# A change to a kernel

A Trainium2 kernel in raw Bass. Each change is traced through the code before it is run; then its result is given, and at the end why.

## The inputs

From the reference program:

~~~python
kernel_name = 'mk_flamingo_gated_d2_seqx_r8_3fe86b'
~~~

The reference program's inputs, by name, type and shape:

~~~text
x: float32 [16, 128, 256]
ctx_2048: float32 [16, 128, 256]
itok_BxS_0_1023: int32 [16, 128]
g_xattn: float32 [2]
g_ffn: float32 [2]
L0_xattn_ssm_kernel: float32 [16, 256]
L0_xattn_D: float32 [16]
L0_ffn_Wr: float32 [16, 256]
L0_ffn_bias: float32 [16]
L0_ffn_Wg: float32 [16, 256, 128]
L0_ffn_Wu: float32 [16, 256, 128]
L0_ffn_Wd: float32 [16, 128, 256]
L0_ffn_sWg: float32 [256, 128]
L0_ffn_sWu: float32 [256, 128]
L0_ffn_sWd: float32 [128, 256]
L1_xattn_W_kvc: float32 [256, 64]
L1_xattn_W_dq: float32 [256, 96]
L1_xattn_W_uq: float32 [96, 2048]
L1_xattn_W_qr: float32 [96, 1024]
L1_xattn_W_uk: float32 [64, 2048]
L1_xattn_W_kr: float32 [64, 64]
L1_xattn_W_uv: float32 [64, 2048]
L1_xattn_W_o: float32 [2048, 256]
L1_ffn_w1: float32 [682, 256]
L1_ffn_w3: float32 [682, 256]
L1_ffn_w2: float32 [256, 682]
~~~

## The kernel

This version passes the check below. Parts that the changes do not touch are left out, as marked.

~~~python
import concourse.bass as bass
from concourse import mybir
from contextlib import ExitStack
B, S, D = 16, 128, 256
NT = 16
DK = D // 128
E, I = 16, 128
NH0, HD0 = 16, 8
NB = 47
H, HD, KVC, QC, R = 16, 128, 64, 96, 64
HID = 682
NC = (HID + 127) // 128
LAST = HID - (NC - 1) * 128
NPAIR = HD0 * (HD0 + 1) // 2
PA = 21
PB = NPAIR - PA
LN_EPS = 1e-5
W_EPS = 1e-9
NEG = -1e30
LOOKBACK = 8
FFN_ROWS = (26, 27)
FFN_SCALE = 24
DVE_SUM = 256
EARLY = 10
UP_BANKS = ((0, 1), (3, 4))
DOWN_BANKS = ((2, 5), (0, 1), (3, 4), (6, 7))
PARTNER = [(i + 16) % 32 for i in range(32)]
SCALE = 1.0 / (HD + R) ** 0.5
C_ID, C_COS, C_SIN, C_K4 = 0, 128, 256, 384
C_TRI, C_THR, C_IOTA, C_BLK, C_UP = 512, 768, 784, 800, 800 + NB
C_J = C_UP + 128
C_B = C_J + HD0
C_TOK = C_B + B
NCF = C_TOK + NT
def flamingo_kernel(nc, x, ctxd, segT, gates, ssm, ssmD, WrT, rbias, Wg, Wu, Wd, sWg, sWu, sWd,
                    Wkvc, Wdq, WuqT, Wqr, WukT, Wkr, WuvT, Wo, w1T, w3T, w2T, constf, out):
    f32, bf16, i32, u32 = mybir.dt.float32, mybir.dt.bfloat16, mybir.dt.int32, mybir.dt.uint32
    ALU = mybir.AluOpType
    ACT = mybir.ActivationFunctionType
    AX = mybir.AxisListType.X
    def diag(d):
        return (d * HD0 - d * (d - 1) // 2) * B
    ctx = ExitStack()
    with ctx:
        def sb(name, shape, dt=f32):
            return ctx.enter_context(nc.sbuf_tensor(name, shape, dt))
        def sem(name):
            return ctx.enter_context(nc.semaphore(name))
# ... lines 49 to 54 left out
        X = sb("X", [128, NT, D])
        XN = sb("XN", [128, NT, D])
        CT = sb("CT", [128, DK, NT, 128])
        QT = sb("QT", [128, DK, NT, 128])
        WE = sb("WE", [128, (DK * E * 2 * I) + E * D])
        WGU = WE[:, 0:DK * E * 2 * I].rearrange("p (k e c) -> p k e c", k=DK, e=E)
        WD = WE[:, DK * E * 2 * I:].rearrange("p (e d) -> p e d", e=E)
# ... lines 62 to 67 left out
        WN = sb("WN", [QC, H // 2, 2, KVC])
        WRA = WE[0:QC, 9216:10240].rearrange("p (m a c) -> p m a c", m=H // 2, a=2)
        R2 = sb("R2", [128, 1536])
        CW = sb("CW", [128, H // 2, D])
        Wk2 = sb("Wk2", [128, DK, 2, KVC])
        Wkrs = sb("Wkrs", [KVC, R])
        Wdqs = sb("Wdqs", [128, DK, QC])
        st = sb("st", [128, NT, 6])
        mv = sb("mv", [128, NT, 2])
        rstd = sb("rstd", [128, NT])
        shift = sb("shift", [128, NT])
        mhalf = sb("mhalf", [128, NT])
        mone = sb("mone", [128, NT])
        second = sb("second", [128, NT])
        expsum = sb("expsum", [128, NT])
# ... lines 83 to 94 left out
        AR = sb("AR", [128, 15872])
        def ar(lo, n):
            return AR[:, lo:lo + n]
        T = ar(0, 4096).rearrange("p (h l) -> p h l", h=NH0)
# ... lines 99 to 105 left out
        RT = ar(6144, 2048)
        SG = 8192
# ... lines 108 to 129 left out
        Q = WE[:, 0:2048].rearrange("p (u h n) -> p u h n", u=2, h=2)
        P = WE[:, 2048:4096].rearrange("p (u i k) -> p u i k", u=2, i=8)
        PT = WE[:, 4096:6144].rearrange("p (u i k) -> p u i k", u=2, i=8)
        ra = WE[:, 6144:7168].rearrange("p (u n) -> p u n", u=2)
        rbm = WE[:, 7168:8192].rearrange("p (u n) -> p u n", u=2)
        CTf = CT[:, :, :, :].rearrange("p k t n -> p (k t n)")
        QTf = QT[:, :, :, :].rearrange("p k t n -> p (k t n)")
        OT = [v.rearrange("p (m b q) -> p m b q", m=H // 2, b=4) for v in (CTf, QTf)]
        xb = XNf[:, 0:1024].rearrange("p (b d) -> p b d", b=4)
        xbT = XNf[:, 1024:2048].rearrange("p (k n) -> p k n", k=DK)
        qc = [XNf[0:QC, 2048 + 512 * i:2560 + 512 * i] for i in range(2)]
# ... lines 141 to 157 left out
        rs = R2[:, 0:16].rearrange("p (u i) -> p u i", u=2)
        nm = R2[:, 16:32].rearrange("p (u i) -> p u i", u=2)
        ri = R2[:, 48:64].rearrange("p (u i) -> p u i", u=2)
        PSt = ctx.enter_context(nc.psum_tensor("PS", [128, 8, 512], f32))
        def bank(k, n=1):
            return PSt[:, k, :] if n == 1 else PSt[:, k:k + n, :]
        Xn = nc.dram_tensor("Xn", [NT * 128, D], f32, kind="Internal").ap()
        YG = nc.dram_tensor("YG", [NB * 128, D], f32, kind="Internal").ap()
        Z = nc.dram_tensor("Z", [NH0, 384], f32, kind="Internal").ap()
        Xm = nc.dram_tensor("Xm", [B, S, D], f32, kind="Internal").ap()
# ... lines 168 to 194 left out
        s.expsum = sem("expsum")
# ... lines 196 to 229 left out
        s.xn3_T = sem("xn3_T")
        s.qc_ready = sem("qc_ready")
        s.qc_sb = sem("qc_sb")
        s.proj_n = sem("proj_n")
        s.s_ready = sem("s_ready")
# ... lines 235 to 275 left out
        s.slots = sem("slots")
# ... lines 277 to 281 left out
        s.rope_read = sem("rope_read")
        s.proj = sem("proj")
        s.q_r = sem("q_r")
        s.p_norm = sem("p_norm")
        s.kr_w = sem("kr_w")
        s.kr_mul = sem("kr_mul")
        s.kr_ready = sem("kr_ready")
        s.xn4 = sem("xn4")
        s.split_lo = sem("split_lo")
        s.g_lo = sem("g_lo")
        s.mask = sem("mask")
        s.kr_sb = sem("kr_sb")
        s.scale_sb = sem("scale_sb")
        s.ternary = sem("ternary")
        s.scale_r = sem("scale_r")
        s.w_last = sem("w_last")
# ... lines 298 to 304 left out
        s.ln3_stats = sem("ln3_stats")
        s.rstd3 = sem("rstd3")
        s.d_stats = sem("d_stats")
        s.rstd4 = sem("rstd4")
        s.rope_mul = sem("rope_mul")
# ... lines 310 to 312 left out
        gat = [sem(f"gat{i}") for i in range(4)]
        ctx_in = [s.ctx0, s.ctx1, s.ctx2, s.ctx3]
        x_in = [s.x0, s.x1, s.x2, s.x3]
        yg_out = [s.yg0, s.yg1, s.yg2, s.yg3]
        block = ctx.enter_context(nc.Block())
        @block.sync
        def _(sp):
            def rows_in(c):
                sp.dma_start(X[:, 4 * c:4 * c + 4, :], x[:, 4 * c:4 * c + 4, :]).then_inc(x_in[c], 16)
            def context_in(c):
                sp.dma_start(CT[:, :, 4 * c:4 * c + 4, :], ctxd[:, :, 4 * c:4 * c + 4, :]).then_inc(ctx_in[c], 16)
            def toeplitz_in(c):
                src = bass.AP(Z.tensor, 384 * 4 * c, [[1, 128], [384, 4], [1, 256]])
                sp.dma_start(T[:, 4 * c:4 * c + 4, :], src).then_inc(toep[c], 16)
            sp.dma_start(dsb[:, :], ssmD.unsqueeze(1)).then_inc(s.ssm, 16)
            sp.wait_ge(s.zk_set, 1)
            sp.dma_start(zk[:, 127:383], ssm).then_inc(s.ssm, 16)
# ... lines 330 to 392 left out
        def _(act):
            act.dma_start(CT[:, :, 0:4, :], ctxd[:, :, 0:4, :]).then_inc(ctx_in[0], 16)
            act.dma_start(gt[:, :], gates.unsqueeze(0).to_broadcast([128, 4])).then_inc(s.small, 16)
            def normalise(t, signal):
                nc.scalar.activation(XN[:, t, :], X[:, t, :], ACT.Identity, bias=shift[:, t:t + 1],
                                     scale=rstd[:, t:t + 1]).then_inc(signal, 1)
            def squares(h):
                act.wait_ge(ctx_in[h // 4], 16)
                if h >= 2:
                    act.wait_ge(s.y_ready, h - 1)
                nc.scalar.activation(kv[:, h % 2, :, 0:HD0 * B], CT[:, :, h, :], ACT.Square).then_inc(s.kv_sq, 1)
# ... lines 404 to 419 left out
            def shared_parts(g):
                act.wait_ge(s.sh_up, g + 1)
                nc.scalar.activation(shs[:, g, :], bank(UP_BANKS[g % 2][0]), ACT.Silu)
                if g >= 2:
                    act.wait_ge(s.sh_h, g - 1)
                nc.scalar.activation(shu[:, g % 2, :], bank(UP_BANKS[g % 2][1]), ACT.Copy).then_inc(s.sh_copied, 1)
# ... lines 426 to 445 left out
            L = RT[:, 0:256]
            nc.scalar.activation(second[:, :], second[:, :], ACT.Exp)
            nc.scalar.activation(L, L, ACT.Exp).then_inc(s.exp_r, 1)
            for g in range(1, 4):
                shared_parts(g)
            for n in range(NB + 4):
                if n < NB:
# ... lines 453 to 455 left out
                    nc.scalar.activation(xgT[:, n % 2, :, :], bank(n % 2)[:, 0:256].rearrange("p (k t) -> p k t", k=DK),
                                         ACT.Copy).then_inc(s.xg_T, 1)
                m = n - 1
                if 0 <= m < NB:
# ... lines 460 to 467 left out
            def latent(g, c):
                if c < 2:
                    act.wait_ge(s.xn3_xp, 2 * g + c + 1)
                    nc.scalar.activation(xbT[:, :, c * 256:(c + 1) * 256], bank(4 if g else 4 + c).rearrange("p (k n) -> p k n", k=DK),
                                         ACT.Copy).then_inc(s.xn3_T, 1)
                else:
                    act.wait_ge(s.qc_ready, g + 1)
                    nc.scalar.activation(qc[g % 2], bank(4 if g else 6)[0:QC, :], ACT.Copy).then_inc(s.qc_sb, 1)
            def q_nope(u):
                act.wait_ge(s.proj_n, u + 1)
                if u >= 2:
                    act.wait_ge(s.s_ready, 2 * u - 2)
                nc.scalar.activation(Q[0:64, u % 2, 0, :], bank(2)[0:64, :], ACT.Copy)
                nc.scalar.activation(Q[64:128, u % 2, 1, :], bank(2)[64:128, :], ACT.Copy).then_inc(s.q_n, 1)
            act.wait_ge(s.ab_w, 8 * 16)
            nc.scalar.activation(Wkrs[:, :], Wkrs[:, :], ACT.Copy, scale=SCALE).then_inc(s.kr_w, 1)
            for c in range(4):
                act.wait_ge(s.kc_ready, c + 1)
                nc.scalar.activation(K01[0:64, :, 32 * c:32 * c + 32].rearrange("p b s -> p s b"),
                                     bank(c % 2)[0:64, :].rearrange("p (s b) -> p s b", b=B), ACT.Copy).then_inc(s.kc_sb, 1)
            for c in range(2):
                act.wait_ge(s.ab_ready, c + 1)
                nc.scalar.activation(WN[:, 4 * c:4 * c + 4, :, :], bank(4 + c)[0:QC, :].rearrange("p (m a c) -> p m a c", a=2, c=KVC),
                                     ACT.Copy, scale=SCALE).then_inc(s.ab_sb, 1)
            for c in range(4):
                act.wait_ge(s.cw_ready, c + 1)
                nc.scalar.activation(CW[:, 2 * c:2 * c + 2, :], bank(6 + c % 2).rearrange("p (m d) -> p m d", m=2),
                                     ACT.Copy).then_inc(s.cw_sb, 1)
            for c in range(2):
                act.wait_ge(s.kt_ready, c + 1)
                nc.scalar.activation(KVr[:, 8 * c:8 * c + 8, :], bank(6 + c).rearrange("p (b c) -> p b c", b=8), ACT.Copy).then_inc(s.kt_sb, 1)
            def split_rows(g, t):
                act.wait_ge(s.xn4_xp, 2 * g + t + 1)
                if g >= 2:
                    act.wait_ge(s.up_ready, NC * (g - 1))
                nc.scalar.activation(xp[g % 2][0][:, :, t * 256:(t + 1) * 256],
                                     bank(t if g else 4).rearrange("p (k n) -> p k n", k=DK), ACT.Copy).then_inc(s.split_hi, 1)
            for c in range(3):
                latent(0, c)
# ... lines 507 to 558 left out
        def _(pe):
# ... lines 560 to 562 left out
            def transpose_rows(u):
                pe.wait_ge(s.xn1, 2 * u + 2)
                if u >= 2:
                    pe.wait_ge(s.x_T, u - 1)
                for t in range(2):
                    for k in range(DK):
                        ins = tr(bank(6 + u % 2)[:, (2 * t + k) * 128:(2 * t + k + 1) * 128],
                                 XN[:, 2 * u + t, k * 128:(k + 1) * 128], ident)
                ins.then_inc(s.x_xp, 1)
# ... lines 572 to 606 left out
            def shared_up(g, c):
                if g >= 2:
                    pe.wait_ge(s.sh_copied, g - 1)
                for k in range(DK):
                    ins = mm(bank(UP_BANKS[g % 2][c]), sWgu[:, k, c, :], QT[:, k, 4 * g:4 * g + 4, :].rearrange("p t n -> p (t n)"),
                             start=(k == 0), stop=(k == DK - 1))
                if c:
                    ins.then_inc(s.sh_up, 1)
            def logits(lo, hi):
                for t in range(lo, hi):
                    for k in range(DK):
                        ins = mm(bank(2)[:, t * E:(t + 1) * E], QT[:, k, t, :], Wr[:, k, :], start=(k == 0), stop=(k == DK - 1))
                return ins
# ... lines 620 to 631 left out
            def shared_down(g):
                pe.wait_ge(s.sh_h, g + 1)
                for t in range(4):
                    ins = mm(bank(DOWN_BANKS[g][t // 2])[:, (t % 2) * 256:(t % 2 + 1) * 256], shs[:, g, t * 128:(t + 1) * 128], sWdn[:, :],
                             start=True, stop=True)
                ins.then_inc(s.sh_dn, 1)
            def turn_rows(t, b3, lo):
                for k in range(DK):
                    ins = tr(bank(b3)[:, lo + k * 128:lo + (k + 1) * 128], XN[:, t, k * 128:(k + 1) * 128], ident)
                return ins
# ... lines 642 to 687 left out
            def spread():
                pe.wait_ge(s.spread, 1)
                pe.wait_ge(s.h_ready, NB)
                for v in range(4):
                    ins = mm(bank(3)[:, v * B:(v + 1) * B], SP4[:, v, :], cf[:, C_B:C_B + B], start=True, stop=True)
                ins.then_inc(s.spread_ps, 1)
# ... lines 694 to 696 left out
            for n in range(NB + 3):
# ... lines 698 to 727 left out
                if 0 <= m < NB:
# ... lines 729 to 733 left out
                    mm(bank(6 + m % 2)[:, 0:D], hT[:, m % 2, :], WD[:, bass.ds(experts.pop(m), 1), :].rearrange("p e d -> p (e d)"),
                       start=True, stop=True).then_inc(s.y_blk, 1)
            spread()
            LATENT = (2, 4, 5)
            def latent(g, c):
                if g >= 2:
                    pe.wait_ge(s.res3, 8 * (g - 1) + LATENT[c] - 9)
                elif g == 1 and c == 0:
                    pe.wait_ge(s.qc_sb, 1)
                if c < 2:
                    pe.wait_ge(s.xn3, 4 * g + 2 * c + 2)
                    if c and g:
                        pe.wait_ge(s.xn3_T, 2 * g + c)
                    elif g:
                        pe.wait_ge(s.qc_ready, g)
                    for b in range(2):
                        for k in range(DK):
                            ins = tr(bank(4 if g else 4 + c)[:, k * 256 + b * 128:k * 256 + (b + 1) * 128], xb[:, 2 * c + b, k * 128:(k + 1) * 128], ident)
                    ins.then_inc(s.xn3_xp, 1)
                elif g == 0:
                    for n in range(2):
                        pe.wait_ge(s.xn3_T, n + 1)
                        for k in range(DK):
                            ins = mm(bank(6)[0:QC, n * 256:(n + 1) * 256], Wdqs[:, k, :], xbT[:, k, n * 256:(n + 1) * 256],
                                     start=(k == 0), stop=(k == DK - 1))
                    ins.then_inc(s.qc_ready, 1)
                else:
                    pe.wait_ge(s.xn3_T, 2 * g + 2)
                    for k in range(DK):
                        ins = mm(bank(4)[0:QC, :], Wdqs[:, k, :], xbT[:, k, :], start=(k == 0), stop=(k == DK - 1))
                    ins.then_inc(s.qc_ready, 1)
            def project(u):
                g, m = u // 8, u % 8
                if m == 0:
                    pe.wait_ge(s.qc_sb, g + 1)
                if u:
                    pe.wait_ge(s.q_n, u)
                    mm(bank(2), WN[:, m, :, :].rearrange("p a c -> p (a c)"), qc[g % 2], start=True, stop=True).then_inc(s.proj_n, 1)
                    pe.wait_ge(s.rope_read, u)
                mm(bank(3), WRA[:, m, :, :].rearrange("p a c -> p (a c)"), qc[g % 2], start=True, stop=True).then_inc(s.proj, 1)
                if u == 0:
                    mm(bank(2), WN[:, m, :, :].rearrange("p a c -> p (a c)"), qc[g % 2], start=True, stop=True).then_inc(s.proj_n, 1)
            def scores(u):
                g = u // 8
                pe.wait_ge(s.q_n, u + 1)
                for a, keys in enumerate((K01, K10)):
                    pe.wait_ge(s.q_r, 2 * u + a + 1)
                    if u >= 1:
                        pe.wait_ge(s.exp_done, 2 * u - 1 + a)
                    mm(bank(a), identb, maskb[:, 4 * g:4 * g + 4, :].rearrange("p b k -> p (b k)"), start=True, stop=False)
                    for b in range(4):
                        ins = mm(bank(a)[:, b * 128:(b + 1) * 128], Q[:, u % 2, a, b * 128:(b + 1) * 128], keys[:, 4 * g + b, :],
                                 start=False, stop=(b == 3))
                    ins.then_inc(s.s_ready, 1)
            def transpose_probs(u):
                pe.wait_ge(s.p_norm, u + 1)
                if u >= 1:
                    pe.wait_ge(s.pt_sb, u)
                for i in range(8):
                    ins = tr(bank(5 + i // 4)[:, (i % 4) * 128:(i % 4 + 1) * 128], P[:, u % 2, i, :], ident)
                ins.then_inc(s.p_xp, 1)
            def attend(u):
                g = u // 8
                pe.wait_ge(s.pt_sb, u + 1)
                if u >= 1:
                    pe.wait_ge(s.ot_ready, u)
                for b in range(4):
                    for a in range(2):
                        ins = mm(bank(7)[64 * a:64 * a + 64, b * 128:(b + 1) * 128], KVr[:, 4 * g + b, :], PT[:, u % 2, 4 * a + b, :],
                                 start=True, stop=True)
                ins.then_inc(s.pv_ready, 1)
            def out_piece(i, b3):
                g, b, half = i // 8, i % 8 // 2, i % 2
                pe.wait_ge(s.ot_ready, 8 * (g + 1))
                for m in range(H // 2):
                    ins = mm(bank(b3)[:, 0:128], OT[g % 2][:, m, b, :], CW[:, m, half * 128:(half + 1) * 128],
                             start=(m == 0), stop=(m == H // 2 - 1))
                ins.then_inc(s.op_ready, 1)
            def keys_rope(c):
                for half in range(2):
                    b = 8 * c + 4 * half
                    ins = mm(bank(c)[64 * half:64 * half + 64, :], Wkrs[:, :], K01[0:64, b:b + 4, :].rearrange("p b s -> p (b s)"),
                             start=True, stop=True)
                ins.then_inc(s.kr_ready, 1)
# ... lines 818 to 852 left out
            def rows(g, t):
                pe.wait_ge(s.xn4, 4 * g + 2 * t + 2)
                if g >= 2:
                    pe.wait_ge(s.split_lo, 2 * (g - 1) + t + 1)
                for b in range(2):
                    for k in range(DK):
                        ins = tr(bank(t if g else 4)[:, k * 256 + b * 128:k * 256 + (b + 1) * 128], x3n[:, 2 * t + b, k * 128:(k + 1) * 128], ident)
                ins.then_inc(s.xn4_xp, 1)
# ... lines 861 to 878 left out
            def down(g, b):
                pe.wait_ge(s.g_lo, NC * (g + 1))
                if g == 0 and b < 2:
                    pe.wait_ge(s.res3, 31 + b)
                else:
                    pe.wait_ge(s.yout, 4 * g + b - 1)
                for c in range(NC):
                    m = min(128, HID - c * 128)
                    for q, part in enumerate(gs[g % 2]):
                        ins = mm(bank(6 + b % 2)[:, 0:D], part[0:m, c, b * 128:(b + 1) * 128], w2q[0:m, c, :],
                                 start=(c == 0 and q == 0), stop=(c == NC - 1 and q == 1))
                ins.then_inc(s.dn_ready, 1)
            pe.wait_ge(s.ab_sb, 2)
            pe.wait_ge(s.kt_sb, 2)
            for c in range(3):
                latent(0, c)
            pe.wait_ge(s.qr_w, 16)
            project(0)
            project(1)
            pe.wait_ge(s.mask, 4)
            pe.wait_ge(s.kr_sb, 1)
            pe.wait_ge(s.kr_mul, 2)
            for u in range(34):
                g, m = u // 8, u % 8
                if u == 16:
                    pe.wait_ge(s.kr_sb, 2)
                if u < 32:
                    scores(u)
                if u + 2 < 32:
# ... lines 908 to 910 left out
                if u >= 10:
                    v = u - 1
                    if v // 8 < 3 and v % 8 in LATENT[0:2]:
                        pe.wait_ge(s.xn3_T, 2 * (v // 8 + 1) + LATENT.index(v % 8) + 1)
                    elif v // 8 < 3 and v % 8 == LATENT[2]:
                        pe.wait_ge(s.qc_sb, v // 8 + 2)
                    elif v == FFN_SCALE:
                        pe.wait_ge(s.scale_sb, 1)
# ... lines 919 to 969 left out
        def _(pool):
# ... lines 971 to 974 left out
            nc.gpsimd.memset(onesf[:, :], 1.0).then_inc(s.memsets, 1)
            pool.wait_ge(s.memsets, 1)
            done = [0]
            def rsqrt(lo, n, wait, value, signal, shifted=False):
                pool.wait_ge(wait, value)
                nc.gpsimd.tensor_scalar(rstd[:, lo:lo + n], mv[:, lo:lo + n, 1], LN_EPS, None, ALU.add).then_inc(s.pool, 1)
                done[0] += 1
                pool.wait_ge(s.pool, done[0])
                ins = tt(rstd[:, lo:lo + n], rstd[:, lo:lo + n], mhalf[:, lo:lo + n], ALU.pow)
                if not shifted:
                    ins.then_inc(signal, 1)
                    return
                ins.then_inc(s.pool, 1)
                nc.gpsimd.tensor_scalar(shift[:, lo:lo + n], mv[:, lo:lo + n, 0], -1.0, None, ALU.mult).then_inc(s.pool, 1)
                done[0] += 2
                pool.wait_ge(s.pool, done[0])
                tt(shift[:, lo:lo + n], shift[:, lo:lo + n], rstd[:, lo:lo + n], ALU.mult).then_inc(signal, n)
            def products(h):
                pool.wait_ge(ctx_in[h // 4], 16)
                if h == 2:
                    pool.wait_ge(s.kv_first, 1)
                if h >= 2:
                    pool.wait_ge(s.y_ready, h - 1)
                for d in range(1, HD0):
                    n = (HD0 - d) * B
                    ins = tt(kv[:, h % 2, :, diag(d):diag(d) + n], CT[:, :, h, 0:n], CT[:, :, h, d * B:], ALU.mult)
                ins.then_inc(s.kv_ready, 1)
# ... lines 1002 to 1012 left out
            def shared_product(g):
                pool.wait_ge(s.sh_copied, g + 1)
                tt(shs[:, g, :], shs[:, g, :], shu[:, g % 2, :], ALU.mult).then_inc(s.sh_h, 1)
            def chained(ins):
                ins.then_inc(s.pool, 1)
                done[0] += 1
                pool.wait_ge(s.pool, done[0])
# ... lines 1020 to 1046 left out
            pool.wait_ge(s.slotsB, 1)
            def gather(b):
                if b >= 4:
                    pool.wait_ge(s.res2, b - 3)
                for q in range(2):
                    pool.indirect_dma_start(out=gb[:, b % 4, q, :], out_offset=None, in_=YG,
                                            in_offset=bass.IndirectOffsetOnAxis(ap=slotB[:, q, b:b + 1], axis=0)).then_inc(gat[b % 4], 16)
            for b in range(4):
                gather(b)
            for b in range(4):
                rsqrt(b, 1, s.ln3_stats, b + 1, s.rstd3)
            for u in range(32):
                v = u - 2
                if 0 <= v < 24 and v % 8 < 4:
                    b = 4 * (v // 8 + 1) + v % 8
                    rsqrt(b, 1, s.ln3_stats, b + 1, s.rstd3)
                    pool.wait_ge(s.rstd3, b + 1)
                if v in (17, 25):
                    rsqrt(v // 8 * 4 - 8, 4, s.d_stats, v // 8 - 1, s.rstd4)
                    pool.wait_ge(s.rstd4, v // 8 - 1)
                pool.wait_ge(s.rope_mul, u + 1)
                if 1 <= u < 25 and (u - 1) % 8 < 4:
                    b = 4 * ((u - 1) // 8 + 1) + (u - 1) % 8
                    pool.wait_ge(gat[b % 4], 32 * (b // 4 + 1))
                if u >= 2:
                    pool.wait_ge(s.s_ready, 2 * u)
                tt(Q[64:128, u % 2, 0, :], ra[64:128, u % 2, :], rbm[64:128, u % 2, :], ALU.add).then_inc(s.q_r, 1)
                pool.wait_ge(s.q_r, 2 * u + 1)
                tt(Q[0:64, u % 2, 1, :], ra[0:64, u % 2, :], rbm[0:64, u % 2, :], ALU.add).then_inc(s.q_r, 1)
                pool.wait_ge(s.q_r, 2 * u + 2)
                if 0 <= v + 2 < 24 and (v + 2) % 8 < 4:
                    gather(4 * ((v + 2) // 8 + 1) + (v + 2) % 8)
            rsqrt(8, 4, s.d_stats, 3, s.rstd4)
            rsqrt(12, 4, s.d_stats, 4, s.rstd4)
        @block.vector
        def _(dve):
# ... lines 1083 to 1087 left out
            def link(ins):
                steps[0] += 1
                ins.then_inc(s.dve, 1)
                dve.wait_ge(s.dve, steps[0])
            def stats(t, wait_last, signal):
                link(nc.vector.bn_stats(st[:, t, :], X[:, t, :]))
                ins = nc.vector.bn_aggr(mv[:, t, :], st[:, t, :])
                if signal is not None:
                    ins.then_inc(signal, 1)
            def normalise(t, dst):
                return ts(dst, X[:, t, :], mv[:, t, 0:1], rstd[:, t:t + 1], ALU.subtract, ALU.mult)
            def both(first, step, n):
                (part, parts), (half, halves) = first.ap[0], first.ap[1]
                return bass.AP(first.tensor, first.offset, [[part, parts], [half, halves], [step, 2], [1, n]])
            nc.vector.memset(zk[:, :], 0.0).then_inc(s.zk_set, 1)
            dve.wait_ge(s.ssm, 32)
            tt(zk[:, 127:128], zk[:, 127:128], dsb[:, :], ALU.add).then_inc(s.zk_d, 1)
            for c in range(4):
                dve.wait_ge(x_in[c], 16)
# ... lines 1107 to 1119 left out
            L = RT[:, 0:256].rearrange("p (t e) -> p t e", t=NT)
# ... lines 1121 to 1124 left out
            def biased(lo, hi):
                return tt(L[:, lo:hi, :], bank(2)[:, lo * E:hi * E].rearrange("p (t e) -> p t e", e=E),
                          rb[:, :].unsqueeze(1).to_broadcast([128, hi - lo, E]), ALU.add)
            def largest(lo, hi):
                for t in range(lo, hi):
                    ins = nc.vector.max(top[:, t, :], L[:, t, :])
                return ins
            def indices(lo, hi):
                for t in range(lo, hi):
                    ins = nc.vector.max_index(idx[:, t, :], top[:, t, :], L[:, t, :])
                return ins
            def onehots(lo, hi):
                link(nc.vector.tensor_copy(idf[:, :, lo:hi].rearrange("p v t -> p t v"), idx[:, lo:hi, 0:2]))
                for v in range(2):
                    ins = tt(oh[:, v, lo:hi, :], idf[:, v, lo:hi].unsqueeze(2).to_broadcast([128, hi - lo, E]),
                             cf[:, C_IOTA:C_IOTA + E].unsqueeze(1).to_broadcast([128, hi - lo, E]), ALU.is_equal)
                return ins
# ... lines 1142 to 1194 left out
            def ob(ap):
                return ap.unsqueeze(2).to_broadcast([128, 16, 16])
            def mb(ap):
                return ap.unsqueeze(1).to_broadcast([128, 16, 16])
# ... lines 1199 to 1235 left out
            def shared_residual(g):
                dve.wait_ge(s.sh_dn, g + 1)
                for c in range(2):
                    t = 4 * g + 2 * c
                    ins = stt(X[:, t:t + 2, :], bank(DOWN_BANKS[g][c]).rearrange("p (t d) -> p t d", t=2), tg[:, 2:3],
                              X[:, t:t + 2, :], ALU.mult, ALU.add)
                ins.then_inc(s.sh_res, 1)
# ... lines 1243 to 1253 left out
            def mask(c, step):
                d = R2[:, 0:512].rearrange("p (b k) -> p b k", b=4)
                if step == 0:
                    link(tt(d, cf[:, C_K4:C_K4 + 128].unsqueeze(1).to_broadcast([128, 4, 128]),
                            segf[:, 4 * c:4 * c + 4].unsqueeze(2).to_broadcast([128, 4, 128]), ALU.subtract))
                elif step == 1:
                    link(tt(d, d, d, ALU.mult))
                else:
                    ts(maskb[:, 4 * c:4 * c + 4, :], d, (LOOKBACK / 2.0) ** 2, NEG, ALU.is_gt, ALU.mult).then_inc(s.mask, 1)
                    dve.wait_ge(s.mask, c + 1)
# ... lines 1264 to 1285 left out
            def combine(b):
                dve.wait_ge(gat[b % 4], 32 * (b // 4 + 1))
                if b == 0:
                    dve.wait_ge(s.xin, 8 * 16)
                link(stt(X[:, b, :], gb[:, b % 4, 0, :], wcB[:, 0, b:b + 1], X[:, b, :], ALU.mult, ALU.add))
                stt(X[:, b, :], gb[:, b % 4, 1, :], wcB[:, 1, b:b + 1], X[:, b, :], ALU.mult, ALU.add).then_inc(s.res2, 1)
                dve.wait_ge(s.res2, b + 1)
                stats(b, None, s.ln3_stats)
            def row(b):
                dve.wait_ge(s.rstd3, b + 1)
                if b >= 4:
                    dve.wait_ge(s.xn3_xp, 2 * (b // 4))
                normalise(b, xb[:, b % 4, :]).then_inc(s.xn3, 1)
            def rope(u):
                dve.wait_ge(s.proj, u + 1)
                if u >= 2:
                    dve.wait_ge(s.q_r, 2 * u - 2)
                for dst, w in ((rbm, sinT), (ra, cosT)):
                    ins = tt(dst[:, u % 2, :].rearrange("p (b s) -> p b s", b=4), bank(3).rearrange("p (b s) -> p b s", b=4),
                             w.unsqueeze(1).to_broadcast([128, 4, 128]), ALU.mult)
                ins.then_inc(s.rope_read, 1)
                dve.wait_ge(s.rope_read, u + 1)
                nc.vector.stream_shuffle(rbm[:, u % 2, :], rbm[:, u % 2, :], PARTNER).then_inc(s.rope_mul, 1)
            def residual(i, b3):
                b, half = 4 * (i // 8) + i % 8 // 2, i % 2
                dve.wait_ge(s.op_ready, i + 1)
                x_ = X[:, b, half * 128:(half + 1) * 128]
                stt(x_, bank(b3)[:, 0:128], tg[:, 1:2], x_, ALU.mult, ALU.add).then_inc(s.res3, 1)
                if half:
                    dve.wait_ge(s.res3, i + 1)
                    stats(b, None, s.d_stats if b % 4 == 3 else None)
            sc = small[:, 40:43]
            def scales():
                dve.wait_ge(s.scale_r, 1)
                ts(sc, bank(4)[:, 0:3], 1.0 / (HID * D), None, ALU.mult).then_inc(s.scale_sb, 1)
                dve.wait_ge(s.scale_sb, 1)
                link(ts(small[:, 43:46], sc, 0.5, None, ALU.mult))
                link(ts(small[:, 46:49], sc, -0.5, None, ALU.mult))
                link(nc.vector.reciprocal(small[:, 50:51], sc[:, 0:1]))
                link(ts(small[:, 50:51], small[:, 50:51], 0.5, None, ALU.mult))
                link(tt(small[:, 49:50], sc[:, 0:1], sc[:, 1:2], ALU.mult))
                link(tt(small[:, 49:50], small[:, 49:50], sc[:, 2:3], ALU.mult))
                link(ts(small[:, 49:50], small[:, 49:50], tg[:, 3:4], 2.0, ALU.mult, ALU.mult))
            def ternary(i, half):
                w, q, n = ((w1f, w1q, DK * HID), (w3f, w3q, DK * HID), (w2f, w2q, NC * D))[i]
                w, q = w.rearrange("p k n -> p (k n)"), q.rearrange("p k n -> p (k n)")
                low = wtmp[:, 0:n]
                if not half:
                    link(ts(low, w, small[:, 46 + i:47 + i], None, ALU.is_lt))
                    return
                stt(q, w, small[:, 43 + i:44 + i], low, ALU.is_gt, ALU.subtract).then_inc(s.ternary, 1)
                dve.wait_ge(s.ternary, i + 1)
            turned = [R2[:, 64 + 512 * z:576 + 512 * z] for z in range(2)]
            def keys_turn(c):
                dve.wait_ge(s.kr_ready, c + 1)
                for z, w in enumerate((cosT, sinT)):
                    ins = tt(turned[z].rearrange("p (b s) -> p b s", b=4),
                             bank(c).rearrange("p (b s) -> p b s", b=4), w.unsqueeze(1).to_broadcast([128, 4, 128]), ALU.mult)
                ins.then_inc(s.kr_mul, 1)
                dve.wait_ge(s.kr_mul, c + 1)
                link(nc.vector.stream_shuffle(turned[1], turned[1], PARTNER))
            def keys_add(c, half):
                b, k = 8 * c + 4 * half, 64 * half
                for lo, dst in ((64, K01), (0, K10)):
                    ins = tt(dst[lo:lo + 64, b:b + 4, :].rearrange("p b s -> p (b s)"), turned[0][k:k + 64, :],
                             turned[1][k:k + 64, :], ALU.add)
                if half:
                    ins.then_inc(s.kr_sb, 1)
                    dve.wait_ge(s.kr_sb, c + 1)
            def rows(g):
                dve.wait_ge(s.rstd4, g + 1)
                if g >= 1:
                    dve.wait_ge(s.xn4_xp, 2 * g)
                for b in range(4):
                    normalise(4 * g + b, x3n[:, b, :]).then_inc(s.xn4, 1)
            def split_rows(g, t):
                h = slice(t * 256, (t + 1) * 256)
                dve.wait_ge(s.split_hi, 2 * g + t + 1)
                tt(xp[g % 2][1][:, :, h], bank(t if g else 4).rearrange("p (k n) -> p k n", k=DK), xp[g % 2][0][:, :, h],
                   ALU.subtract).then_inc(s.split_lo, 1)
            def output(g, b, b3):
                dve.wait_ge(s.dn_ready, 4 * g + b + 1)
                stt(X[:, 4 * g + b, :], bank(b3)[:, 0:D], small[:, 49:50], X[:, 4 * g + b, :], ALU.mult, ALU.add).then_inc(s.yout, 1)
            dve.wait_ge(s.spread_ps, 1)
            nc.vector.tensor_copy(slotB[:, :, :], bank(3)[:, 0:2 * B].rearrange("p (v b) -> p v b", v=2))
# ... lines 1371 to 1373 left out
                dve.wait_ge(s.kc_ready, c + 1)
                nc.vector.tensor_copy(K10[64:128, :, 32 * c:32 * c + 32].rearrange("p b s -> p s b"),
                                      bank(c % 2)[64:128, :].rearrange("p (s b) -> p s b", b=B)).then_inc(s.kc10_sb, 1)
            keys_turn(0)
            combine(0)
            keys_add(0, 0)
            combine(1)
            keys_add(0, 1)
            combine(2)
            combine(3)
            for b in range(4):
                row(b)
            keys_turn(1)
            keys_add(1, 0)
            keys_add(1, 1)
            rope(0)
            rope(1)
            for u in range(34):
                if u < 32:
                    for a in range(2):
                        h = slice(4 * a, 4 * a + 4)
                        dve.wait_ge(s.s_ready, 2 * u + a + 1)
                        red(nm[:, u % 2, h], bank(a).rearrange("p (i k) -> p i k", i=4), AX, ALU.max, negate=True).then_inc(s.max_ready, 1)
                if u < 24 and u % 8 < 4:
                    combine(4 * (u // 8 + 1) + u % 8)
                if u == FFN_SCALE + 1:
                    scales()
# ... lines 1401 to 1403 left out
                    row(4 * ((u - 1) // 8 + 1) + (u - 1) % 8)
                if u == FFN_ROWS[0] - 1:
                    rows(0)
                if u + 2 < 32:
                    rope(u + 2)
                if u < 32:
                    dve.wait_ge(s.exp_done, 2 * u + 2)
                    link(nc.vector.reciprocal(ri[:, u % 2, :], rs[:, u % 2, :]))
                    tt(P[:, u % 2], P[:, u % 2], ri[:, u % 2, :].unsqueeze(2).to_broadcast([128, 8, 128]), ALU.mult).then_inc(s.p_norm, 1)
                if u == 19:
                    nc.vector.memset(w2f[:, NC - 1, :], 0.0).then_inc(s.w_abs, 1)
# ... lines 1415 to 1443 left out
_OUT = (B, S, D)
def _rotation_order():
    import numpy as np
    r = np.arange(R)
    return r % 16 + 16 * (r // 32) + R // 2 * (r % 32 // 16)
# ... lines 1449 to 1453 left out
    half = R // 2
# ... lines 1455 to 1468 left out
def kernel(x, ctx_2048, itok_BxS_0_1023, g_xattn, g_ffn, L0_xattn_ssm_kernel, L0_xattn_D, L0_ffn_Wr, L0_ffn_bias,
# ... lines 1470 to 1476 left out
    def t(a):
        return np.ascontiguousarray(np.asarray(a).T)
    def tiles(a):
        return np.ascontiguousarray(np.asarray(a).reshape(B, NH0, HD0, D).transpose(2, 0, 1, 3)).reshape(128, NT, D)
    def back(a, axis):
        a = np.asarray(a)
        halves = a.reshape(a.shape[:axis] + (DK, 128) + a.shape[axis + 1:])
        return np.ascontiguousarray(np.flip(halves, axis + 1)).reshape(a.shape)
# ... lines 1485 to 1495 left out
    for name, a in given.items():
        a = np.ascontiguousarray(a)
        arrays[f"in_{name}"] = a
        args.append(nc.dram_tensor(f"in_{name}", a.shape, mybir.dt.from_np(a.dtype), kind="ExternalInput").ap())
    args.append(nc.dram_tensor("out_0", _OUT, mybir.dt.float32, kind="ExternalOutput").ap())
# ... lines 1501 to 1504 left out
~~~

## The check

Each version is built for the chip and then run in the instruction-level simulator with its race detector on. The run must end, and the outputs must be finite and agree with the reference within bounds. A version can fail by a data race, a semaphore race, a deadlock, NaN or inf, wrong values, a read of memory that it has not written, or a refusal by the build. The simulator fills memory that was never written with NaN and refuses most reads of bytes that still belong to an earlier tile. The race detector takes semaphore waits and drains, with what follows from them, as order. Queue order serves between TensorE's matmuls and transposes, except in the row-tile case below; on another engine it does not order a compute instruction's write after an earlier compute instruction's read, whatever the distance. It also counts as data races, when nothing orders them, two engines on one PSUM bank and 32-partition quadrant, reads included; two matmuls from different row tiles of one tiling mode into one bank and quadrant; and two Pool instructions in which different Q7 cores both read or both write the same 16 partitions, the cores being counted from each operand's start partition. A wait on an engine's compute instruction covers its earlier compute instructions. Most reads of SBUF or PSUM bytes last written under another tensor's name are refused, padding included.

## Change 1, to the kernel above

~~~diff
--- before.py
+++ after.py
@@ -24,6 +24,7 @@
 EARLY = 10
 UP_BANKS = ((0, 1), (3, 4))
 DOWN_BANKS = ((2, 5), (0, 1), (3, 4), (6, 7))
+SUMS_DVE = (0, 1)
 PARTNER = [(i + 16) % 32 for i in range(32)]
 SCALE = 1.0 / (HD + R) ** 0.5
 C_ID, C_COS, C_SIN, C_K4 = 0, 128, 256, 384
@@ -158,6 +159,7 @@
         rs = R2[:, 0:16].rearrange("p (u i) -> p u i", u=2)
         nm = R2[:, 16:32].rearrange("p (u i) -> p u i", u=2)
         ri = R2[:, 48:64].rearrange("p (u i) -> p u i", u=2)
+        kr1 = WE[:, 8192:8704]
         PSt = ctx.enter_context(nc.psum_tensor("PS", [128, 8, 512], f32))
         def bank(k, n=1):
             return PSt[:, k, :] if n == 1 else PSt[:, k:k + n, :]
@@ -282,6 +284,7 @@
         s.rope_read = sem("rope_read")
         s.proj = sem("proj")
         s.q_r = sem("q_r")
+        s.q_rd = sem("q_rd")
         s.p_norm = sem("p_norm")
         s.kr_w = sem("kr_w")
         s.kr_mul = sem("kr_mul")
@@ -291,6 +294,9 @@
         s.g_lo = sem("g_lo")
         s.mask = sem("mask")
         s.kr_sb = sem("kr_sb")
+        s.kr1_sb = sem("kr1_sb")
+        s.qc_first = sem("qc_first")
+        s.qc_left = sem("qc_left")
         s.scale_sb = sem("scale_sb")
         s.ternary = sem("ternary")
         s.scale_r = sem("scale_r")
@@ -314,6 +320,10 @@
         ctx_in = [s.ctx0, s.ctx1, s.ctx2, s.ctx3]
         x_in = [s.x0, s.x1, s.x2, s.x3]
         yg_out = [s.yg0, s.yg1, s.yg2, s.yg3]
+        def rope_sums(u, a):
+            on_dve = u in SUMS_DVE
+            earlier = [v for v in range(u) if (v in SUMS_DVE) == on_dve]
+            return (s.q_rd if on_dve else s.q_r), 2 * len(earlier) + a + 1
         block = ctx.enter_context(nc.Block())
         @block.sync
         def _(sp):
@@ -470,9 +480,14 @@
                     act.wait_ge(s.xn3_xp, 2 * g + c + 1)
                     nc.scalar.activation(xbT[:, :, c * 256:(c + 1) * 256], bank(4 if g else 4 + c).rearrange("p (k n) -> p k n", k=DK),
                                          ACT.Copy).then_inc(s.xn3_T, 1)
+                elif g == 0:
+                    act.wait_ge(s.qc_first, 1)
+                    nc.scalar.activation(qc[0][:, 0:256], bank(6)[0:QC, 0:256], ACT.Copy).then_inc(s.qc_left, 1)
+                    act.wait_ge(s.qc_ready, 1)
+                    nc.scalar.activation(qc[0][:, 256:512], bank(7)[0:QC, 0:256], ACT.Copy).then_inc(s.qc_sb, 1)
                 else:
                     act.wait_ge(s.qc_ready, g + 1)
-                    nc.scalar.activation(qc[g % 2], bank(4 if g else 6)[0:QC, :], ACT.Copy).then_inc(s.qc_sb, 1)
+                    nc.scalar.activation(qc[g % 2], bank(4)[0:QC, :], ACT.Copy).then_inc(s.qc_sb, 1)
             def q_nope(u):
                 act.wait_ge(s.proj_n, u + 1)
                 if u >= 2:
@@ -496,6 +511,10 @@
             for c in range(2):
                 act.wait_ge(s.kt_ready, c + 1)
                 nc.scalar.activation(KVr[:, 8 * c:8 * c + 8, :], bank(6 + c).rearrange("p (b c) -> p b c", b=8), ACT.Copy).then_inc(s.kt_sb, 1)
+            act.wait_ge(s.kr_ready, 2)
+            nc.scalar.activation(kr1, bank(1), ACT.Copy).then_inc(s.kr1_sb, 1)
+            act.wait_ge(s.slots, 1)
+            nc.scalar.activation(expsum[:, :], second[:, :], ACT.Exp)
             def split_rows(g, t):
                 act.wait_ge(s.xn4_xp, 2 * g + t + 1)
                 if g >= 2:
@@ -750,13 +769,12 @@
                         for k in range(DK):
                             ins = tr(bank(4 if g else 4 + c)[:, k * 256 + b * 128:k * 256 + (b + 1) * 128], xb[:, 2 * c + b, k * 128:(k + 1) * 128], ident)
                     ins.then_inc(s.xn3_xp, 1)
-                elif g == 0:
-                    for n in range(2):
-                        pe.wait_ge(s.xn3_T, n + 1)
+                    if g == 0:
+                        pe.wait_ge(s.xn3_T, c + 1)
                         for k in range(DK):
-                            ins = mm(bank(6)[0:QC, n * 256:(n + 1) * 256], Wdqs[:, k, :], xbT[:, k, n * 256:(n + 1) * 256],
+                            ins = mm(bank(6 + c)[0:QC, 0:256], Wdqs[:, k, :], xbT[:, k, c * 256:(c + 1) * 256],
                                      start=(k == 0), stop=(k == DK - 1))
-                    ins.then_inc(s.qc_ready, 1)
+                        ins.then_inc(s.qc_ready if c else s.qc_first, 1)
                 else:
                     pe.wait_ge(s.xn3_T, 2 * g + 2)
                     for k in range(DK):
@@ -777,7 +795,7 @@
                 g = u // 8
                 pe.wait_ge(s.q_n, u + 1)
                 for a, keys in enumerate((K01, K10)):
-                    pe.wait_ge(s.q_r, 2 * u + a + 1)
+                    pe.wait_ge(*rope_sums(u, a))
                     if u >= 1:
                         pe.wait_ge(s.exp_done, 2 * u - 1 + a)
                     mm(bank(a), identb, maskb[:, 4 * g:4 * g + 4, :].rearrange("p b k -> p (b k)"), start=True, stop=False)
@@ -890,18 +908,19 @@
                 ins.then_inc(s.dn_ready, 1)
             pe.wait_ge(s.ab_sb, 2)
             pe.wait_ge(s.kt_sb, 2)
-            for c in range(3):
+            for c in range(2):
                 latent(0, c)
             pe.wait_ge(s.qr_w, 16)
+            pe.wait_ge(s.qc_left, 1)
             project(0)
             project(1)
             pe.wait_ge(s.mask, 4)
             pe.wait_ge(s.kr_sb, 1)
-            pe.wait_ge(s.kr_mul, 2)
+            pe.wait_ge(s.kr1_sb, 1)
             for u in range(34):
                 g, m = u // 8, u % 8
-                if u == 16:
-                    pe.wait_ge(s.kr_sb, 2)
+                if u and u % 8 == 0:
+                    pe.wait_ge(s.kr_sb, u // 8 + 1)
                 if u < 32:
                     scores(u)
                 if u + 2 < 32:
@@ -975,8 +994,11 @@
             nc.gpsimd.memset(onesf[:, :], 1.0).then_inc(s.memsets, 1)
             pool.wait_ge(s.memsets, 1)
             done = [0]
-            def rsqrt(lo, n, wait, value, signal, shifted=False):
+            def rsqrt(lo, n, wait, value, signal, shifted=False, added=False):
                 pool.wait_ge(wait, value)
+                if added:
+                    tt(rstd[:, lo:lo + n], rstd[:, lo:lo + n], mhalf[:, lo:lo + n], ALU.pow).then_inc(signal, 1)
+                    return
                 nc.gpsimd.tensor_scalar(rstd[:, lo:lo + n], mv[:, lo:lo + n, 1], LN_EPS, None, ALU.add).then_inc(s.pool, 1)
                 done[0] += 1
                 pool.wait_ge(s.pool, done[0])
@@ -1053,8 +1075,24 @@
                                             in_offset=bass.IndirectOffsetOnAxis(ap=slotB[:, q, b:b + 1], axis=0)).then_inc(gat[b % 4], 16)
             for b in range(4):
                 gather(b)
-            for b in range(4):
-                rsqrt(b, 1, s.ln3_stats, b + 1, s.rstd3)
+            for b in range(2):
+                rsqrt(b, 1, s.ln3_stats, b + 1, s.rstd3, added=True)
+            gather(4)
+            for b in range(2, 4):
+                rsqrt(b, 1, s.ln3_stats, b + 1, s.rstd3, added=True)
+            for b in range(5, 8):
+                gather(b)
+            def rope_sum(u):
+                pool.wait_ge(s.rope_mul, u + 1)
+                if 1 <= u < 25 and (u - 1) % 8 < 4:
+                    b = 4 * ((u - 1) // 8 + 1) + (u - 1) % 8
+                    pool.wait_ge(gat[b % 4], 32 * (b // 4 + 1))
+                if u >= 2:
+                    pool.wait_ge(s.s_ready, 2 * u)
+                tt(Q[64:128, u % 2, 0, :], ra[64:128, u % 2, :], rbm[64:128, u % 2, :], ALU.add).then_inc(s.q_r, 1)
+                pool.wait_ge(*rope_sums(u, 0))
+                tt(Q[0:64, u % 2, 1, :], ra[0:64, u % 2, :], rbm[0:64, u % 2, :], ALU.add).then_inc(s.q_r, 1)
+                pool.wait_ge(*rope_sums(u, 1))
             for u in range(32):
                 v = u - 2
                 if 0 <= v < 24 and v % 8 < 4:
@@ -1064,17 +1102,9 @@
                 if v in (17, 25):
                     rsqrt(v // 8 * 4 - 8, 4, s.d_stats, v // 8 - 1, s.rstd4)
                     pool.wait_ge(s.rstd4, v // 8 - 1)
-                pool.wait_ge(s.rope_mul, u + 1)
-                if 1 <= u < 25 and (u - 1) % 8 < 4:
-                    b = 4 * ((u - 1) // 8 + 1) + (u - 1) % 8
-                    pool.wait_ge(gat[b % 4], 32 * (b // 4 + 1))
-                if u >= 2:
-                    pool.wait_ge(s.s_ready, 2 * u)
-                tt(Q[64:128, u % 2, 0, :], ra[64:128, u % 2, :], rbm[64:128, u % 2, :], ALU.add).then_inc(s.q_r, 1)
-                pool.wait_ge(s.q_r, 2 * u + 1)
-                tt(Q[0:64, u % 2, 1, :], ra[0:64, u % 2, :], rbm[0:64, u % 2, :], ALU.add).then_inc(s.q_r, 1)
-                pool.wait_ge(s.q_r, 2 * u + 2)
-                if 0 <= v + 2 < 24 and (v + 2) % 8 < 4:
+                if u not in SUMS_DVE:
+                    rope_sum(u)
+                if 8 <= v + 2 < 24 and (v + 2) % 8 < 4:
                     gather(4 * ((v + 2) // 8 + 1) + (v + 2) % 8)
             rsqrt(8, 4, s.d_stats, 3, s.rstd4)
             rsqrt(12, 4, s.d_stats, 4, s.rstd4)
@@ -1290,7 +1320,12 @@
                 link(stt(X[:, b, :], gb[:, b % 4, 0, :], wcB[:, 0, b:b + 1], X[:, b, :], ALU.mult, ALU.add))
                 stt(X[:, b, :], gb[:, b % 4, 1, :], wcB[:, 1, b:b + 1], X[:, b, :], ALU.mult, ALU.add).then_inc(s.res2, 1)
                 dve.wait_ge(s.res2, b + 1)
-                stats(b, None, s.ln3_stats)
+                if b >= 4:
+                    stats(b, None, s.ln3_stats)
+                    return
+                link(nc.vector.bn_stats(st[:, b, :], X[:, b, :]))
+                link(nc.vector.bn_aggr(mv[:, b, :], st[:, b, :]))
+                ts(rstd[:, b:b + 1], mv[:, b, 1:2], LN_EPS, None, ALU.add).then_inc(s.ln3_stats, 1)
             def row(b):
                 dve.wait_ge(s.rstd3, b + 1)
                 if b >= 4:
@@ -1299,13 +1334,19 @@
             def rope(u):
                 dve.wait_ge(s.proj, u + 1)
                 if u >= 2:
-                    dve.wait_ge(s.q_r, 2 * u - 2)
+                    dve.wait_ge(*rope_sums(u - 2, 1))
                 for dst, w in ((rbm, sinT), (ra, cosT)):
                     ins = tt(dst[:, u % 2, :].rearrange("p (b s) -> p b s", b=4), bank(3).rearrange("p (b s) -> p b s", b=4),
                              w.unsqueeze(1).to_broadcast([128, 4, 128]), ALU.mult)
                 ins.then_inc(s.rope_read, 1)
                 dve.wait_ge(s.rope_read, u + 1)
                 nc.vector.stream_shuffle(rbm[:, u % 2, :], rbm[:, u % 2, :], PARTNER).then_inc(s.rope_mul, 1)
+                if u in SUMS_DVE:
+                    dve.wait_ge(s.rope_mul, u + 1)
+                    if u >= 2:
+                        dve.wait_ge(s.s_ready, 2 * u - 2)
+                    for a, lo in ((0, 64), (1, 0)):
+                        tt(Q[lo:lo + 64, u % 2, a, :], ra[lo:lo + 64, u % 2, :], rbm[lo:lo + 64, u % 2, :], ALU.add).then_inc(s.q_rd, 1)
             def residual(i, b3):
                 b, half = 4 * (i // 8) + i % 8 // 2, i % 2
                 dve.wait_ge(s.op_ready, i + 1)
@@ -1337,10 +1378,15 @@
                 dve.wait_ge(s.ternary, i + 1)
             turned = [R2[:, 64 + 512 * z:576 + 512 * z] for z in range(2)]
             def keys_turn(c):
-                dve.wait_ge(s.kr_ready, c + 1)
+                if c:
+                    dve.wait_ge(s.kr1_sb, 1)
+                    dve.wait_ge(s.kr_sb, 2)
+                else:
+                    dve.wait_ge(s.kr_ready, 1)
+                src = kr1 if c else bank(0)
                 for z, w in enumerate((cosT, sinT)):
                     ins = tt(turned[z].rearrange("p (b s) -> p b s", b=4),
-                             bank(c).rearrange("p (b s) -> p b s", b=4), w.unsqueeze(1).to_broadcast([128, 4, 128]), ALU.mult)
+                             src.rearrange("p (b s) -> p b s", b=4), w.unsqueeze(1).to_broadcast([128, 4, 128]), ALU.mult)
                 ins.then_inc(s.kr_mul, 1)
                 dve.wait_ge(s.kr_mul, c + 1)
                 link(nc.vector.stream_shuffle(turned[1], turned[1], PARTNER))
@@ -1349,9 +1395,7 @@
                 for lo, dst in ((64, K01), (0, K10)):
                     ins = tt(dst[lo:lo + 64, b:b + 4, :].rearrange("p b s -> p (b s)"), turned[0][k:k + 64, :],
                              turned[1][k:k + 64, :], ALU.add)
-                if half:
-                    ins.then_inc(s.kr_sb, 1)
-                    dve.wait_ge(s.kr_sb, c + 1)
+                ins.then_inc(s.kr_sb, 1)
             def rows(g):
                 dve.wait_ge(s.rstd4, g + 1)
                 if g >= 1:
@@ -1374,26 +1418,25 @@
                 dve.wait_ge(s.kc_ready, c + 1)
                 nc.vector.tensor_copy(K10[64:128, :, 32 * c:32 * c + 32].rearrange("p b s -> p s b"),
                                       bank(c % 2)[64:128, :].rearrange("p (s b) -> p s b", b=B)).then_inc(s.kc10_sb, 1)
+            combine(0)
+            combine(1)
+            row(0)
+            combine(2)
+            row(1)
+            combine(3)
+            row(2)
+            row(3)
             keys_turn(0)
-            combine(0)
             keys_add(0, 0)
-            combine(1)
-            keys_add(0, 1)
-            combine(2)
-            combine(3)
-            for b in range(4):
-                row(b)
-            keys_turn(1)
-            keys_add(1, 0)
-            keys_add(1, 1)
             rope(0)
-            rope(1)
             for u in range(34):
                 if u < 32:
                     for a in range(2):
                         h = slice(4 * a, 4 * a + 4)
                         dve.wait_ge(s.s_ready, 2 * u + a + 1)
                         red(nm[:, u % 2, h], bank(a).rearrange("p (i k) -> p i k", i=4), AX, ALU.max, negate=True).then_inc(s.max_ready, 1)
+                if u == 0:
+                    rope(1)
                 if u < 24 and u % 8 < 4:
                     combine(4 * (u // 8 + 1) + u % 8)
                 if u == FFN_SCALE + 1:
@@ -1404,6 +1447,12 @@
                     row(4 * ((u - 1) // 8 + 1) + (u - 1) % 8)
                 if u == FFN_ROWS[0] - 1:
                     rows(0)
+                if u == 6:
+                    keys_add(0, 1)
+                if u == 13:
+                    keys_turn(1)
+                if u in (14, 15):
+                    keys_add(1, u - 14)
                 if u + 2 < 32:
                     rope(u + 2)
                 if u < 32:
~~~

### Trace

1. Hunks in order.
 - `SUMS_DVE = (0, 1)`; `kr1 = WE[:, 8192:8704]`; semaphores `q_rd`, `kr1_sb`, `qc_first`, `qc_left`; helper `rope_sums`.
 - ACT: `latent(0, 2)` copies `qc[0]` in halves from banks 6 and 7; a copy of bank 1 into `kr1`; an Exp of `second` into `expsum`.
 - PE: the group 0 query product moves into `latent(0, c)`, banks 6 and 7; `scores` uses `rope_sums`; `kr_mul` wait becomes `kr1_sb`; `kr_sb` is waited at u = 8, 16, 24.
 - Pool: `rsqrt(added=True)`; gathers 4 to 7 move before the loop; sums 0 and 1 leave Pool.
 - DVE: `combine(b<4)` writes `rstd`; `rope` does sums 0 and 1; `keys_turn`/`keys_add` are spread over u = 6, 13, 14, 15; `rope(1)` moves into u = 0.

2. `rope_sums`. u=0 gives `q_rd` 1, 2; u=1 gives 3, 4; u=2 gives `q_r` 1, 2; u=31 gives 59, 60. DVE increments `q_rd` four times and Pool increments `q_r` 60 times, each from one engine in order. `rope(2)` waits `q_rd` 2, `rope(3)` 4, `rope(4)` `q_r` 2, `rope(31)` `q_r` 56. All counts are reachable.

3. Are the DVE sums ordered after their inputs? `ra` is the last multiply and carries `rope_read`; the shuffle follows that wait and carries `rope_mul`; the adds follow `dve.wait_ge(s.rope_mul, u + 1)`. Both inputs start at partition `lo`, so they share a quadrant and the vector page's hang condition does not arise. `Q` bytes for u=0, 1 were last expert weights, and `proj` puts the add after PE's expert reads. ACT writes the other partition halves. Pool's first write, u=2, waits `s_ready` 4, so scores 0 and 1 are done with the slots.

4. Does the start-up cycle close? DVE runs `rope(0)` (needs `proj` 1), then waits `s_ready`. PE runs `project(0)`, then `project(1)`, which needs `q_n` 1 and `rope_read` 1, both given. PE `scores(0)` needs `q_rd` 1, 2: given by `rope(0)`. DVE reduces banks 0 and 1, then `rope(1)` needs `proj` 2: already issued. The next projection needs `rope_read` 2 from that call. `scores(1)` needs `q_rd` 3, 4 from the same call. No cycle.

5. Group 0 latent. PE `latent(0,0)`: `xn3` 2, transposes to bank 4, `xn3_xp` 1; ACT copies, `xn3_T` 1; PE multiplies into bank 6, `qc_first`. `latent(0,1)`: `xn3` 4, bank 5, `xn3_xp` 2, `xn3_T` 2, bank 7, `qc_ready` 1. ACT's order (c = 0, 1, 2) never needs a later PE step. Banks 6 and 7 were read by the `KVr` copies, and `pe.wait_ge(s.kt_sb, 2)` precedes. Could `transpose_probs` (banks 5, 6) or `attend` (bank 7) meet the ACT reads? `project(0)` waits `qc_sb` 1, issued after both ACT reads. The two halves cover all 512 columns of `qc[0]`.

6. Banks 0 and 1 before `scores(0)`. Bank 1 has ACT as reader, closed by `kr1_sb` 1. Bank 0 has `keys_turn(0)` as reader, and `kr_sb` 1 comes after `kr_mul` is waited. ACT waits `kr_ready` 2 ahead of its latents: is `keys_rope(1)` issued ahead of PE's latents? The printed lines from `pe.wait_ge(s.ab_sb, 2)` to the loop hold no such call, and the old `kr_mul` 2 wait before the loop could only pass if it ran earlier. So it is issued before.

7. `kr1` bytes are columns 8192 to 8703 of `WE`: expert 0 and 1 of `WD`. PE's expert products precede `keys_rope` in PE order, so `kr_ready` covers them. `rbm` ends at 8192 and `WRA` starts at 9216. Other views of `WE` may be in left-out lines; none printed overlaps. DVE reads it at u=13 after `kr1_sb`.

8. Keys. `kr_sb` now counts halves: (0,0) 1, u=6 2, u=14 3, u=15 4. PE at u=8 waits 2 for batches 4 to 7, u=16 waits 3, u=24 waits 4: each matches the group. DVE reaches u=6, 14, 15 ahead of those. `turned` occupies `R2` 64 to 1087, clear of `rs`, `nm` and `ri`, and must hold from set-up to u=6; `mask` uses `R2[:, 0:512]`, but no `mask` call stands in the printed stretch after `keys_turn(0)`, and PE needs `mask` 4 before the loop. Does `keys_turn(1)` overwrite too soon? `dve.wait_ge(s.kr_sb, 2)` closes it. Writes to `K01`/`K10` batches 4 to 15 miss the batches PE is then reading.

9. Removing `keys_turn(0)` from in front of `combine(0)` takes away a DVE self-wait; `wcB` is written by DVE shortly before. `slotB`'s copy carries no increment, so `slotsB` is raised in the left-out lines directly after it. If `wcB`'s copy is there, before or on that increment, the chain `slotsB`, gather, `gat[0]` 32 orders it.

10. `rstd`: DVE adds eps after a linked `bn_aggr`, raising `ln3_stats`; Pool raises to the power and signals `rstd3`; `row(b)` waits that. Older readers of `rstd` feed PE work before `spread_ps`, which DVE has waited. `done[0]` is unchanged when `added`, matching no `s.pool` increment.

11. Pool gathers: `gather(4)` waits `res2` 1, whose increment is `combine(0)`'s last read of slot 0; the sum to 64 on `gat[0]` starts only after DVE passed 32. `rsqrt(0)`, `rsqrt(1)` precede it, so `row(0)` and `row(1)` are served; 5 to 7 wait `res2` 2 to 4. In the loop, u=8 gathers 8 and needs `res2` 5 from u=0. Skipped Pool waiting on `gat[0]` 64 is covered, since `combine(4)` waits 64 and `gather(8)` follows it. Pool at u=2 needs `ln3_stats` 5, from DVE u=0. No deadlock.

12. `row(0)` now writes `xb` (`XNf` 0 to 1023) before DVE waits `kr_ready`. Could PE still read those bytes? `spread_ps` and `kc_ready` 4 cover the expert phase and the keys product; whether weights for `ab` or `cw` are staged in `XN` is in left-out lines, so nothing printed shows a conflict.

13. The ACT Exp writes `expsum`, whose readers are left out. The weights reach PE through `spread()`, and PE's `kr_ready` follows it, so readers that feed `SP4` are ordered. `s.slots` is an older semaphore whose increments are not printed.

14. Weighing: all printed counts and orders close. The riskiest new access is the late `kr1`/`turned` use, closed by `kr1_sb` and `kr_sb` 2; the residual doubt is the earlier `row(0)` write against unseen staging, a possible data race. The forecast is a pass.

Verdict before the run: it passes the check (chance of passing: 72 in 100).

### Result

The version failed with a data race.

~~~text
RaceCondition: Serialization hazard (Pool instruction with Q7 core 4 reading SBUF partitions 64-79 then Pool instruction with Q7 core 0 reading SBUF partitions 64-79): the earlier instruction completes at semaphore $254 >= 64 and engine Pool has only waited for $254 >= 32 when the current instruction issues; two Q7 cores both reading, or both writing, the same 16 SBUF partitions at the same time can corrupt data and hang the Pool engine (seen on trn2 hardware). Make the Pool engine wait for the earlier instruction's completion before it issues the current one.
Earlier instruction:
I-6814 :  PL DMACopy out=[dt.float32@AR_set+7424:[[15872, 128], [1, 256]]] in=[dt.float32@YG_set:[[256, 6016], [1, 256]], dt.int32@slotB_set+22:[[32, 128], [1, 1]], R[Pool_last_index_6812]] queue=qPoolDynamic mode=Copy oob_is_err=True cce_op=AluOpType.bypass single_packet=False ant_dge_precooked=False  update:S[gat2]+=16
Current instruction:
I-6830 :  PL TensorTensor wait:S[s_ready]>=4 out=[dt.float32@WE_set+786432:[[12288, 64], [1, 512]]] in=[dt.float32@WE_set+792576:[[12288, 64], [1, 512]], dt.float32@WE_set+793600:[[12288, 64], [1, 512]]] op=AluOpType.add  update:S[q_r]++1
~~~

## Trying a fix

The earlier instruction is half q = 1 of `gather(6)`: `slotB` offset 22 is 16 + 6, and it raises `gat2` to 64. Its core 4 reads offsets on partitions 64-79. The current one is the first add of `rope_sum(2)` (`s_ready` 4), whose operands start at partition 64, so core 0 reads those partitions. Pool has only `gat2` 32, which follows from `res2` 3. The change issues gathers 5 to 7 before the loop, but `rope_sum` still waits one gather per step: gather 5 at u = 2, 6 at u = 3, 7 at u = 4. Gather 7 is exposed likewise; gather 4 is covered through `ln3_stats` 5. All four have to be complete before the first Pool add from partition 64. Waiting inside `rope_sum(2)` leaves the early gathers and the `rsqrt` calls in place. From gather 8 on, each is still waited in the next step.

~~~diff
--- before.py
+++ after.py
@@ -1085,5 +1085,8 @@
             def rope_sum(u):
                 pool.wait_ge(s.rope_mul, u + 1)
-                if 1 <= u < 25 and (u - 1) % 8 < 4:
+                if u == 2:
+                    for b in range(4, 8):
+                        pool.wait_ge(gat[b % 4], 32 * (b // 4 + 1))
+                elif 9 <= u < 25 and (u - 1) % 8 < 4:
                     b = 4 * ((u - 1) // 8 + 1) + (u - 1) % 8
                     pool.wait_ge(gat[b % 4], 32 * (b // 4 + 1))
~~~

At u = 2 Pool waits 64 on each of the four `gat` semaphores, so no offset read is open when core 0 takes partitions 64-79. The counts are reachable: gathers 4 to 7 are already issued and need nothing later. Gathers 8 to 11 raise `gat` only afterwards in Pool's order. The remaining risk is a fault the stop at u = 2 hid, chiefly around `turned` at u = 6 or `kr1` at u = 13, where left-out lines may use the same bytes. Chance of passing: 82 in 100.

The patched version deadlocked.

~~~text
DeadlockException: Deadlock detected!
simulate(): machine quiescent with 15 timeline(s) still parked — deadlock:
  Core 0: PE is stuck at I-5725 (EventSemaphore, just before kernel.py:827): kr_sb (Sem223) is 4 and must be >= 5. Everything found on this core that adds to it has run; DVE I-8539 (TensorTensor, kernel.py:1399) is the last in program order.
  Core 0: SP is stuck at I-185 (DMACopy, kernel.py:400): yout (Sem136) is 0 and 
~~~

### A second try, on top of the first

The first cause held and its patch did its work: the race on `gat2` is gone, and a deadlock that it hid now shows. PE waits for `kr_sb` 5 and the count stands at 4. Change 1 made `keys_add` raise `kr_sb` once per half: set-up, u = 6, u = 14 and u = 15, four in all, and no later call is printed. It also made PE wait `u // 8 + 1` whenever `u and u % 8 == 0`. The PE loop is `range(34)`, so besides u = 8, 16 and 24 (counts 2, 3, 4) the test holds at u = 32 and asks for 5. No group 4 exists and `scores` stops at u = 31, so that wait guards nothing. The condition has to stop below 32. The `SP` line names `yout` 0, likely only a consequence; the message is cut there.

~~~diff
--- before.py
+++ after.py
@@ -920,5 +920,5 @@
             for u in range(34):
                 g, m = u // 8, u % 8
-                if u and u % 8 == 0:
+                if u in (8, 16, 24):
                     pe.wait_ge(s.kr_sb, u // 8 + 1)
                 if u < 32:
~~~

PE now waits `kr_sb` 2, 3 and 4 at u = 8, 16 and 24, one count for each key group that `scores` reads after the first, and passes u = 32 without a wait. All four increments exist, so the stall ends. No protection is lost, since nothing reads keys after u = 31. The tail of the loop and the last `down` and `output` steps have not run yet, but the change leaves their printed lines alone, so the remaining risk is small. Chance of passing: 90 in 100.

The patched version passed the check.

The pass confirms both patches: the first try's run had already cleared the `gat2` race, and the last patch clears the `kr_sb` stall, though the patched version was not run on a chip. Both faults are cured. The early gathers stay; given up is the overlap of the first Pool sum with gathers 6 and 7, which the hazard requires. The doubt about `turned` and `kr1` rested on left-out lines and brought no failure.

## Why change 1 failed

The check states the first rule: two Pool instructions race when different Q7 cores both read or both write the same 16 partitions and nothing orders them, the cores being counted from each operand's start partition. The Trainium skill's GPSIMD page agrees that consecutive Pool instructions do not hold the cores back. Before the change, the loop issued at most one gather per trip and waited for it before the next sum. A chip can be harmed when such reads overlap, by corruption or a hang.

The second rule is that a wait for at least a count ends only if the increments ahead of it can reach that count. Before the change, the loop's one `kr_sb` wait stood under `if u == 16:`, asked for 2, and both increments existed.

The trace in hindsight. Step 11 went wrong. "Skipped Pool waiting on `gat[0]` 64 is covered" is true, but it tested one gather of four and only slot reuse and progress. Before the u = 2 sum the counts that Pool had waited for were `gat[0]` 64, `gat[1]` 64, `gat[2]` 32, `gat[3]` 32. The `slotB` read at start 0 was never compared with operands starting at 64, though the check names that conflict.

Steps 1 and 8 also go wrong in one place: they list the `kr_sb` waits as u = 8, 16, 24 only, and the loop's trip u = 32 was not evaluated. The first try's run stopped there. The patched version lacks this fault, by `if u in (8, 16, 24):`. Step 14's "all printed counts and orders close" is therefore false twice over: the reads of gathers 6 and 7 are not ordered before the u = 2 sum, and the `kr_sb` wait for 5 cannot be met.

To carry over. When Pool gathers are issued in a batch ahead of Pool compute whose start partition makes another Q7 core read, or write, the same 16 partitions as a gather does, check that Pool has waited for each gather's full count before the first such instruction. When a wait inside a loop is generalised, evaluate it on the extra tail trips too.
